# A change to a kernel

A Trainium2 kernel in raw Bass. Each change is traced through the code before it is run; then its result is given, and at the end why.

## The inputs

From the reference program:

~~~python
kernel_name = 'mk_flamingo_gated_d1_seqx_r2_0bf9e9'
~~~

The reference program's inputs, by name, type and shape:

~~~text
x: float32 [16, 256, 1024]
ctx_512: float32 [16, 256, 256]
g_xattn: float32 [1]
g_ffn: float32 [1]
L0_ffn_w_cls: float32 [64, 1024]
L0_ffn_bias: float32 [64]
L0_ffn_w_gate_up: float32 [32, 1024, 1024]
L0_ffn_w_down: float32 [32, 512, 1024]
~~~

## The kernel

This version passes the check below. Parts that the changes do not touch are left out, as marked.

~~~python
from contextlib import ExitStack
import concourse.bass as bass
from concourse import mybir
F32 = mybir.dt.float32
F16 = mybir.dt.float16
I32 = mybir.dt.int32
U32 = mybir.dt.uint32
ALU = mybir.AluOpType
ACT = mybir.ActivationFunctionType
AXX = mybir.AxisListType.X
P = 128
D = 32
G = 4
KV = 8
NH = G * KV
S = 256
T2 = S // P
H = NH * D
KB = H // P
NROUTED = 32
NALL = 64
TOPK = 8
CAP = 512
CT = CAP // P
# ... lines 25 to 29 left out
XS_SCALE = 64.0
C_SCALE = 16.0
W_SCALE = 256.0
A_SCALE = 32.0
# ... lines 34 to 40 stand in the diff
BLOCK_ORDER = (1, 2, 3, 0)
Y_BANK = (4, 0, 2, 4)
FREE = 2
Y_FREE = 8
class Tally:
    def __init__(self, engine, sem, base=0):
        self.engine, self.sem, self.base, self.n = engine, sem, base, 0
    def add(self, instruction):
        instruction.then_inc(self.sem, 1)
        self.n += 1
        return self.base + self.n
    def wait(self, value=None):
        self.engine.wait_ge(self.sem, self.base + self.n if value is None else value)
    def close(self, steps):
        assert self.n == steps, (self.n, steps)
def gated_block_kernel(nc, x, ctx_512, g_xattn, g_ffn, w_cls, bias, w_gate_up, w_down, out, nb=16, ne=NROUTED):
# ... lines 57 to 68 left out
    with ExitStack() as whole:
# ... lines 70 to 72 left out
        def sem(name):
            return whole.enter_context(nc.semaphore(name))
# ... lines 75 to 78 left out
        first = ExitStack()
        stack.append(first)
        x1 = sb("x1", [P, T2, H])
# ... lines 82 to 85 left out
        cx = sb("cx", [P, T2, KV, D])
        kd = sb("kd", [P, T2, KV, 96], F16)
# ... lines 88 to 91 left out
        xn = sb("xn", [P, T2, H])
# ... lines 93 to 98 left out
        x2 = sb("x2", [P, T2, H])
        xs = sb("xs", [P, T2, 2, H], F16)
        xt = sb("xt", [P, 2, T2, KB, P], F16)
        wc = sb("wc", [P, KB, 2, NALL], F16)
        stats = sb("stats", [P, 2, T2, 2, 6])
        mv = sb("mv", [P, 2, T2, 2])
        veps = sb("veps", [P, 2, T2])
        rstd = sb("rstd", [P, 2, T2])
        nmr = sb("nmr", [P, 2, T2])
# ... lines 108 to 117 left out
        iota_e = sb("iota_e", [P, NROUTED])
        slot0 = sb("slot0", [P, NROUTED])
        token = sb("token", [P, T2, TOPK])
# ... lines 121 to 130 left out
        topf = sb("topf", [P, T2, TOPK])
# ... lines 132 to 138 left out
        coef = sb("coef", [P, T2, NROUTED])
        pos = sb("pos", [P, T2, NROUTED])
        place = sb("place", [P, T2, NROUTED])
        carry = sb("carry", [P, NROUTED])
        hot = sb("hot", [P, T2, TOPK, NROUTED])
        pick = sb("pick", [P, 2, T2, TOPK, NROUTED])
        picked = sb("picked", [P, 2, T2 * TOPK])
        dest = sb("dest", [P, 2, T2 * TOPK], I32)
        entry = sb("entry", [P, 2, T2 * TOPK, 2], I32)
# ... lines 148 to 173 left out
        x1_in, cx_in, xr_in = sem("x1_in"), sem("cx_in"), sem("xr_in")
# ... lines 175 to 178 left out
        lists_out = [sem("lists_out0"), sem("lists_out1")]
# ... lines 180 to 189 left out
        pool_order = sem("pool_order")
# ... lines 191 to 199 left out
        khi_ready = sem("khi_ready")
        kd_ready = sem("kd_ready")
        x_full = sem("x_full")
# ... lines 203 to 209 left out
        x2_ready = sem("x2_ready")
        xhi_ready = sem("xhi_ready")
        xs_ready = sem("xs_ready")
# ... lines 213 to 218 stand in the diff
        gt_full, gt_free = sem("gt_full"), sem("gt_free")
        gu_full = sem("gu_full")
        sg_ready, a32_ready = sem("sg_ready"), sem("a32_ready")
        ahi_ready, alo_ready = sem("ahi_ready"), sem("alo_ready")
        y_full, y_free = sem("y_full"), sem("y_free")
        def on(b, lag):
            return not isinstance(b, int) or 0 <= b + lag < nb
        def at_step(b, n):
            return isinstance(b, int) and b == n
        def fills_of(step):
            lag = {"K": 1, "Q": 2, "M": 1, "X": -2, "L": -2, "C": -2}
# ... lines 230 to 234 left out
        def of_p(b, name):
            return nth_fill(b - 1, name)
# ... lines 237 to 257 left out
        def nth_norm1(b):
            return 2 * b - 2 + (max(0, 3 - b) if isinstance(b, int) else 0)
        def nth_norm2(b):
            return 2 * b + 5 - (max(0, b + 4 - nb) if isinstance(b, int) else 0)
        def loops(eng, step, hinted=None, lead=3):
            for b in range(-2, lead):
                step(b, b % 2)
            trips = (nb - 3 - lead) // 2
            with (nc.Fori(0, trips, engines=[hinted], hint_back_edge=True) if hinted else eng.Fori(0, trips)) as i:
                step(2 * i + lead, 1)
                step(2 * i + lead + 1, 0)
            for b in range(nb - 3, nb + 3):
# ... lines 270 to 275 stand in the diff
            step(0, 0, False)
            with eng.Fori(0, (ne - 4) // 2) as i:
                step(2 * i + 1, 1, False)
# ... lines 279 to 286 left out
        def _(sp):
            sp.dma_start(gates[:, 0:1], g_xattn.rearrange("(a b) -> a b", a=1).to_broadcast([P, 1])).then_inc(small_in, 16)
            sp.dma_start(gates[:, 1:2], g_ffn.rearrange("(a b) -> a b", a=1).to_broadcast([P, 1])).then_inc(small_in, 16)
            sp.dma_start(bias_b[:], bias.rearrange("(a b) -> a b", a=1).to_broadcast([P, NALL])).then_inc(small_in, 16)
# ... lines 291 to 293 left out
            def load_x(b):
                if not is_first(b):
                    sp.wait_ge(xq_ready, 2 * b)
                sp.dma_start(x1[:], x_v[b]).then_inc(x1_in, 16)
            def load_c(b):
                if not is_first(b):
                    sp.wait_ge(kd_ready, b)
                sp.dma_start(cx[:], c_v[b].rearrange("p t (k d) -> p t k d", d=D)).then_inc(cx_in, 16)
            def q_rows(b, par, hf):
                sp.wait_ge(qlo_ready, 4 * b + 2 * hf + 2)
                for c, src in ((0, qh), (1, qh), (2, ql)):
                    for g in range(G):
                        sp.dma_start(qs[32 * c:32 * c + 32, par, head(4 * hf, g):head(4 * hf, g) + 4, :],
                                     src[32 * g:32 * g + 32, hf]).then_inc(q_in[hf], 16)
            def load_v(b, par):
                if not (isinstance(b, int) and b < 2):
                    sp.wait_ge(v_full, 8 * (b - 1))
                for t in range(T2):
                    sp.dma_start(vf[:, par, t, :, 0:D],
                                 c_v[b][:, t].rearrange("p (k d) -> p k d", d=D)).then_inc(v_in, 16)
            def maxima_rows(b, par, hf):
# ... lines 315 to 317 left out
                for part in range(2):
                    sp.dma_start(qs[96 + part:97 + part, par, hs:hs + NH // 2, :],
                                 mrow[16 * part:16 * part + 16, hf, :]).then_inc(mrow_in[hf], 16)
# ... lines 321 to 324 left out
            def store_x2(b):
                sp.wait_ge(x2_ready, b + 1)
                sp.dma_start(o_v[b], x2[:]).then_inc(x2_out, 16)
            def store_pairs(b):
                sp.wait_ge(xs_ready, 2 * b + 2)
                sp.dma_start(pairs_v[b], xs[:].rearrange("p t a h -> p t (a h)")).then_inc(pairs_out, 16)
# ... lines 331 to 410 left out
        def _(pool):
            def const(ins):
                ins.then_inc(pool_order, 1)
                pool_n[0] += 1
                pool.wait_ge(pool_order, pool_n[0])
# ... lines 416 to 440 left out
            n0 = pool_n[0]
            def carry_wait(n):
                pool.wait_ge(pool_order, n0 + n)
                pool.tensor_tensor(spare[:, 2:3], spare[:, 3:4], spare[:, 3:4], ALU.mult).then_inc(pool_order, 1)
            def power(which, n):
                pool.wait_ge(var_ready, n)
                pool.tensor_tensor(rstd[:, which], veps[:, which], half[:], ALU.pow).then_inc(rstd_ready, 1)
            def norm1(b):
                power(0, nth_norm1(b))
            def norm2(b):
                power(1, nth_norm2(b))
            def low_q(b, k):
                taken, n = q_taken(b, f"Q{k}")
                pool.wait_ge(taken, n)
                pool.tensor_tensor(ql[:, k // 2, 2 * (k % 2):2 * (k % 2) + 2], qf[:, k % 2],
# ... lines 456 to 463 stand in the diff
            def scatter(b, par, n0, n1):
                if n0 == 0:
# ... lines 466 to 472 stand in the diff
                        in_=entry[:, par, n, :], in_offset=None, bounds_check=NROUTED * CAP - 1,
# ... lines 474 to 484 stand in the diff
                        norm2(b - 1)
                    if kv == 3 and at_step(b, nb):
# ... lines 487 to 499 stand in the diff
                        low_q(b + 2, 3)
            loops(pool, step, lead=5)
            for half_out in lists_out:
                pool.wait_ge(half_out, 8 * T2 * TOPK * nb)
            pool.memset(slots[:], 0).then_inc(stage1, 1)
            pool.wait_ge(stage1, 4)
            pool.wait_ge(pairs_out, 16 * nb)
            pool.wait_ge(x2_out, 16 * nb)
            pool.wait_ge(xg_clear, 1)
            n0 += carries(nb + 3)
            def gather(e, par):
# ... lines 511 to 513 left out
                carry_wait(e if isinstance(e, int) and e < 2 else (CT + 1) * (e - 2) + 2)
                for c in range(CT):
                    pool.indirect_dma_start(
                        out=xg[:, c].rearrange("p a h -> p (a h)"), out_offset=None, in_=pairs,
                        in_offset=bass.IndirectOffsetOnAxis(ap=gslots[:, par, c, 0:1].bitcast(U32), axis=0),
                        bounds_check=ntok - 1, oob_is_err=False).then_inc(first_in[c] if is_first(e) else gathered, 16)
            def add(e, par, last):
                pool.wait_ge(slots_in[par], 8 * e + 16 if par == 0 else 8 * (e + 1))
                if not is_first(e):
                    pool.wait_ge(added, 16 * CT * e)
                for i, c in enumerate(BLOCK_ORDER):
                    pool.wait_ge(y_free, 8 * e + 2 * (i + 1) + Y_FREE)
                    carry_wait((CT + 1) * e + i + 3 - (max(0, e + 3 - ne) if isinstance(e, int) else 0))
                    pool.indirect_dma_start(
                        out=o_rows, out_offset=bass.IndirectOffsetOnAxis(ap=slots[:, par, c, 0:1].bitcast(U32), axis=0),
                        in_=ys[:, c, :], in_offset=None, bounds_check=ntok - 1, oob_is_err=False,
                        compute_op=ALU.add).then_inc(added, 16)
# ... lines 531 to 539 left out
        def _(act):
            act.wait_ge(small_in, 64)
            act.activation(tgate[:], gates[:], ACT.Tanh).then_inc(setup_act, 1)
            act.activation(wcpair[:, 0, :], wcraw, ACT.Copy, scale=W_SCALE).then_inc(setup_act, 1)
            act.wait_ge(consts, 2)
            def norm_q(b, t):
                if t == 0:
                    act.wait_ge(nmr_ready, nth_norm1(b))
                    if not is_first(b):
# ... lines 549 to 569 stand in the diff
                act.activation(ks[0:96, par, 4 * u:4 * u + 4, :].rearrange("p k s -> p (k s)"), ps_x16[x][0:96, :],
                               ACT.Copy).then_inc(x_free[x], 1)
            def q_stack(b, k):
                act.wait_ge(x_full, of_q(b, f"Q{k}"))
                if k % 2 == 0 and not is_first(b):
                    act.wait_ge(q_in[k // 2], 192 * b)
                if not (is_first(b) and k < 2):
                    act.wait_ge(qlo_ready, 4 * b + k - 1)
                x = x_bank(f"Q{k}", b - 2)
                rows = ps_x[x].rearrange("p (k s) -> p k s", k=2)
                act.activation(qh[:, k // 2, 2 * (k % 2):2 * (k % 2) + 2], rows, ACT.Copy)
                act.activation(qf[:, k % 2], rows, ACT.Copy).then_inc(x_free[x], 1)
            def m_rows(b, hf):
                act.wait_ge(x_full, fill_m(b, hf))
                if not is_first(b):
                    act.wait_ge(mrow_in[hf], 32 * b)
                x = x_bank(f"M{hf}", step_p(b, f"M{hf}"))
                act.activation(mrow[:, hf, :], ps_x16[x][0:32, 0:S], ACT.Copy).then_inc(x_free[x], 1)
            def x_stack(b, u):
                act.wait_ge(x_full, of_r(b, f"X{u}"))
                x = x_bank(f"X{u}", step_r(b, f"X{u}"))
                act.activation(xt[:, u % 2, u // 2].rearrange("p k s -> p (k s)"), ps_x16[x],
                               ACT.Copy).then_inc(x_free[x], 1)
            def router_exp(b):
                act.wait_ge(lneg_ready, b + 1)
                for t in range(T2):
                    act.activation(lexp[:, t], lg[:, t], ACT.Exp, bias=lneg[:, t:t + 1],
                                   scale=1.0 / (XS_SCALE * W_SCALE)).then_inc(lexp_ready, 1)
            def exps(b, kv, tt):
# ... lines 599 to 601 left out
                for pr in range(2):
                    act.wait_ge(t_full, 32 * b + 4 * kv + 2 * tt + pr + 1)
                    act.activation(prob[:, u, 512 * pr:512 * pr + 512], ps_t[:, pr], ACT.Exp,
                                   scale=1.0 / (XS_SCALE * C_SCALE * float(D) ** 0.5)).then_inc(t_free, 1)
            def take_heads(b, kv):
# ... lines 607 to 610 left out
                act.activation(ot[:, kv % 2], ps_v, ACT.Copy).then_inc(v_free, 1)
            def gu_hi(e, j, h):
# ... lines 613 to 616 left out
                act.activation(wgu[:, j % 2, h, 0], wraw[:, j, h * HALF:(h + 1) * HALF], ACT.Copy,
                               scale=W_SCALE).then_inc(wgu_hi, 1)
            def dn_hi(e, n2):
                act.wait_ge(w_in[FB + n2], 32 * (e + 1))
                if not is_first(e):
                    act.wait_ge(y_full, 8 * e)
                act.activation(wdn[:, n2, 0], wraw[:, FB + n2], ACT.Copy, scale=W_SCALE).then_inc(wdn_hi, 1)
            def step(b, par):
                for kv in range(KV):
                    if on(b, 0):
# ... lines 627 to 660 stand in the diff
            act.wait_ge(lexp_ready, 2 * nb)
            act.activation(tgate[:, 0:1], tgate[:, 1:2], ACT.Copy).then_inc(stage1, 1)
            act.wait_ge(stage1, 4)
            act.activation(tgate[:, 0:1], tgate[:, 1:2], ACT.Copy).then_inc(y_free, Y_FREE)
            def silu(e, j):
# ... lines 666 to 668 left out
                act.activation(sg[:, j % 2], ps_gu[:, j % 2, 0], ACT.Silu, scale=1.0 / (XS_SCALE * W_SCALE)).then_inc(sg_ready, 1)
            def act_hi(e, j):
# ... lines 671 to 674 left out
                act.activation(apair[:, 0, j], a32[:, j % 2], ACT.Copy).then_inc(ahi_ready, 1)
            def y_out(e, par, i, n2):
# ... lines 677 to 680 left out
                act.activation(ys[:, c, n2 * 512:(n2 + 1) * 512], psum[:, Y_BANK[i] + n2, :], ACT.Copy,
                               scale=slots[:, par, c, 1:2].bitcast(F32)).then_inc(y_free, 1)
# ... lines 683 to 700 left out
        def _(dve):
            setup = Tally(dve, dve_order)
            def link(ins, tally):
                tally.add(ins)
                tally.wait()
            dve.wait_ge(setup_act, 2)
            dve.tensor_copy(tg_at[:], tgate[:, 0:1]).then_inc(setup_dve, 1)
            dve.tensor_scalar(tg_ff[:], tgate[:, 1:2], ROUTE_SCALE / (A_SCALE * W_SCALE), None, ALU.mult).then_inc(setup_dve, 1)
            dve.scalar_tensor_tensor(out=wcpair[:, 1, :], in0=wcraw, scalar=W_SCALE, in1=wcpair[:, 0, :],
                                     op0=ALU.mult, op1=ALU.subtract).then_inc(setup_dve, 1)
            for u in range(2):
                dve.wait_ge(wc_t, u + 1)
                dve.tensor_copy(wc[:, :, u, :], ps_x16[0][:, 0:KB * NALL].rearrange("p (k e) -> p k e", k=KB)).then_inc(setup_dve, 1)
            dve.wait_ge(consts, 2)
# ... lines 715 to 724 stand in the diff
                    tally.add(dve.bn_aggr(mv[:, which, t], stats[:, which, t]))
                tally.wait()
                scale = XS_SCALE ** -2
                dve.tensor_scalar(veps[:, which], mv[:, which, :, 1], scale, LN_EPS * scale, ALU.mult, ALU.add).then_inc(var_ready, 1)
            def norm_shift(which, n):
# ... lines 730 to 738 stand in the diff
                                         in0=cx[:].rearrange("p t k d -> p (t k) d"), scalar=C_SCALE,
                                         in1=kd[:, :, :, 0:D].rearrange("p t k d -> p (t k) d"),
                                         op0=ALU.mult, op1=ALU.subtract).then_inc(kd_ready, 1)
            def maxima(b, kv, t):
                for pr in range(2):
                    n = 32 * b + 4 * kv + 2 * t + pr
                    dve.wait_ge(s_full, n + 1)
                    if kv % 4 == 0 and t == 0 and pr == 0 and not is_first(b):
# ... lines 747 to 750 left out
            def max_pairs(b, hf, tally):
                dve.wait_ge(s_free, 32 * b + 16 * (hf + 1))
                if not is_first(b):
                    dve.wait_ge(x_full, fill_m(b - 1, hf))
                src = mx[:, :, hf * 16:hf * 16 + 16]
                link(dve.tensor_scalar(mpair[:, hf, :, 0, :], src, -1.0 / M_SCALE, None, ALU.mult), tally)
                dve.scalar_tensor_tensor(out=mpair[:, hf, :, 1, :], in0=src, scalar=-1.0 / M_SCALE,
                                         in1=mpair[:, hf, :, 0, :], op0=ALU.mult, op1=ALU.subtract).then_inc(mpair_ready, 1)
            def heads_out(b, kv, tally):
                dve.wait_ge(o_full, 8 * b + kv + 1)
                link(dve.reciprocal(recip[:], ps_o[:, :, :, D]), tally)
                dve.tensor_tensor(at[:, :, G * kv:G * kv + G, :], ps_o[:, :, :, 0:D],
                                  recip[:].unsqueeze(3).to_broadcast([P, T2, G, D]), ALU.mult).then_inc(o_free, 1)
            def residual(b, tally):
                dve.wait_ge(xr_in, 16 * (b + 1))
                dve.wait_ge(o_free, 8 * (b + 1))
                if not is_first(b):
                    dve.wait_ge(x2_out, 16 * b)
                    dve.wait_ge(xs_ready, 2 * b)
# ... lines 770 to 778 stand in the diff
            def bc(ap, shape):
                return ap.to_broadcast(shape)
            def router_a(b, tally):
                x = x_bank("L", step_r(b, "L"))
                dve.wait_ge(x_full, of_r(b, "L"))
                dve.tensor_reduce(lg[:], ps_x[x][:, 0:2 * T2 * NALL].rearrange("p (t a e) -> p t e a", t=T2, a=2),
                                  AXX, ALU.add).then_inc(x_free[x], 1)
                dve.wait_ge(x_free[x], before("L", step_r(b, "L")) + 1)
                link(dve.tensor_reduce(lmax[:], lg[:], AXX, ALU.max), tally)
                dve.tensor_scalar(lneg[:], lmax[:], -1.0 / (XS_SCALE * W_SCALE), None, ALU.mult).then_inc(lneg_ready, 1)
            def router_b(b, tally):
                dve.wait_ge(lexp_ready, 2 * b + 2)
                link(dve.tensor_reduce(lsum[:], lexp[:], AXX, ALU.add), tally)
                link(dve.reciprocal(lrec[:], lsum[:]), tally)
                link(dve.tensor_tensor(score[:], lexp[:], bc(lrec[:].unsqueeze(2), [P, T2, NALL]), ALU.mult), tally)
                link(dve.tensor_tensor(biased[:], score[:], bc(bias_b[:].unsqueeze(1), [P, T2, NALL]), ALU.add), tally)
                carry_wait(tally)
# ... lines 796 to 801 stand in the diff
                    tally.add(dve.match_replace(left[:, t], top[:, t], biased[:, t], -1e30))
                tally.wait()
                dve.tensor_tensor(mask[:], left[:], biased[:], ALU.not_equal).then_inc(mask_ready, 1)
                tally.add(dve.tensor_copy(topf[:], topi[:]))
            def router_w(b, tally):
                dve.wait_ge(mask_ready, b + 1)
                tally.wait()
# ... lines 809 to 818 stand in the diff
                link(dve.tensor_tensor(wzero[:], wzero[:], wrec[:], ALU.mult), tally)
                link(dve.tensor_scalar(wzero[:], wzero[:], ROUTE_SCALE, 1.0, ALU.mult, ALU.add), tally)
                link(dve.scalar_tensor_tensor(out=wfac[:, :, 0], in0=wzero[:, :, 0], scalar=tg_ff[:], in1=wrec[:, :, 0],
                                              op0=ALU.mult, op1=ALU.mult), tally)
                link(dve.tensor_tensor(coef[:], wsel[:, :, 0:NROUTED], bc(wfac[:], [P, T2, NROUTED]), ALU.mult), tally)
            def positions(b, tally):
                x = x_bank("C", step_r(b, "C"))
                dve.wait_ge(x_full, of_r(b, "C"))
# ... lines 827 to 837 stand in the diff
            def entries_b(b, par, tally):
                tally.wait()
                link(dve.tensor_reduce(picked[:], pick[:].rearrange("p w t k e -> p w (t k) e"), AXX, ALU.add), tally)
                if not (isinstance(b, int) and b < 2):
                    dve.wait_ge(lists_out[par], 8 * T2 * TOPK * (b - par))
                tally.add(dve.tensor_scalar(dest[:, par], picked[:, 0], NO_SLOT, None, ALU.add))
                tally.add(dve.tensor_copy(entry[:, par, :, 1].bitcast(F32), picked[:, 1]))
# ... lines 845 to 854 stand in the diff
                return orders(3) + own(3) * (b - 3)
            def gu_lo(e, j, h):
                dve.wait_ge(wgu_hi, 2 * FB * e + 2 * j + h + 1)
                dve.scalar_tensor_tensor(out=wgu[:, j % 2, h, 1], in0=wraw[:, j, h * HALF:(h + 1) * HALF], scalar=W_SCALE,
                                         in1=wgu[:, j % 2, h, 0], op0=ALU.mult, op1=ALU.subtract).then_inc(wgu_lo, 1)
            def dn_lo(e, n2):
                dve.wait_ge(wdn_hi, 2 * e + n2 + 1)
                dve.scalar_tensor_tensor(out=wdn[:, n2, 1], in0=wraw[:, FB + n2], scalar=W_SCALE, in1=wdn[:, n2, 0],
                                         op0=ALU.mult, op1=ALU.subtract).then_inc(wdn_lo, 1)
            def step(b, par):
                tally = Tally(dve, dve_order, orders(b))
                def scored(kv, t):
                    if kv == 0 and on(b, 0):
                        maxima(b, KV - 1, t)
                    if kv > 0 and on(b, 1):
# ... lines 870 to 887 stand in the diff
                    if kv >= 3 and on(b, 0):
# ... lines 889 to 912 stand in the diff
                        dve.wait_ge(v_full, 8 * nb)
                        dve.memset(xg[:], 0.0).then_inc(xg_clear, 1)
                tally.close(own(b))
            loops(dve, step, mybir.EngineType.DVE)
            dve.wait_ge(x_free[x_bank("C", nb + 1)], before("C", nb + 1) + 1)
# ... lines 918 to 922 left out
            def take_t(e, u):
                c, part = u // 2, u % 2
# ... lines 925 to 927 left out
            def gate_up(e, j):
# ... lines 929 to 933 left out
                dve.scalar_tensor_tensor(out=a32[:, j % 2], in0=ps_gu[:, j % 2, 1],
                                         scalar=A_SCALE / (XS_SCALE * W_SCALE), in1=sg[:, j % 2],
                                         op0=ALU.mult, op1=ALU.mult).then_inc(a32_ready, 1)
# ... lines 937 to 959 left out
        def _(pe):
# ... lines 961 to 975 left out
            def k_transpose(b, u):
                pe.wait_ge(kd_ready, b + 1)
                px = take_bank(f"K{u}", b - 1)
                for k in range(4):
                    for t in range(T2):
                        mm = pe.transpose(px[0:96, k * S + t * P:k * S + (t + 1) * P], kd[:, t, 4 * u + k, 0:96], ident[:])
                mm.then_inc(x_full, 1)
# ... lines 983 to 1047 left out
            def x_transpose(b, u):
# ... lines 1049 to 1053 left out
                mm.then_inc(x_full, 1)
            def logits(b):
# ... lines 1056 to 1065 left out
                mm.then_inc(x_full, 1)
            def counts(b):
# ... lines 1068 to 1076 left out
                pe.matmul(px[:, 2 * n:3 * n], ones[:], m1, start=False, stop=True).then_inc(x_full, 1)
            def step(b, par):
# ... lines 1079 to 1085 left out
                        values(b - 1, 1 - par, kv + KV - 2, u)
                    if kv >= 2 and on(b, 0):
                        values(b, par, kv - 2, u)
                for kv in range(KV):
# ... lines 1090 to 1097 stand in the diff
                    if on(b, 0):
                        scores_t(b, par, kv, 1)
                    scored(kv, 1)
                    if kv < 3 and on(b, -1):
                        o_transpose(b - 1, kv + KV - 3)
                    if kv >= 3 and on(b, 0):
                        o_transpose(b, kv - 3)
                    valued(kv, 1)
                    if kv == 1 and on(b, 0):
# ... lines 1107 to 1112 stand in the diff
                        m_transpose(b + 1, 0)
                    if kv == 6 and on(b, -2):
                        counts(b - 2)
# ... lines 1116 to 1120 left out
            pe.wait_ge(x_free[x_bank("C", nb + 1)], before("C", nb + 1) + 1)
            pe.transpose(ps_x16[1][0:32, 0:P], ident[:, 0:32], ident[:]).then_inc(stage1, 1)
            def t_rows(e, u, skipped=0):
                c, part = u // 2, u % 2
# ... lines 1125 to 1244 left out
~~~

## The check

Each version is built for the chip and then run in the instruction-level simulator with its race detector on. The run must end, and the outputs must be finite and agree with the reference within bounds. A version can fail by a data race, a semaphore race, a deadlock, NaN or inf, wrong values, a read of memory that it has not written, or a refusal by the build. The simulator fills memory that was never written with NaN and refuses most reads of bytes that still belong to an earlier tile.

## Change 1, to the kernel above

~~~diff
--- before.py
+++ after.py
@@ -34,7 +34,7 @@
 M_SCALE = 32768.0
 VW = 2 * D
 NO_SLOT = float(1 << 20)
-FILLS = ["K0", "X1", "M1", "X2", "X3", "K1", "Q0", "L", "Q1", "M0", "Q2", "C", "Q3", "X0"]
+FILLS = ["K0", "X1", "K1", "M1", "X2", "X3", "Q0", "L", "Q1", "M0", "Q2", "C", "Q3", "X0"]
 Q_SLOT = {3: 0, 4: 1, 6: 2}
 CHUNKS = FB + 2
 HALF = 1024
@@ -213,6 +213,7 @@
         lneg_ready, lexp_ready = sem("lneg_ready"), sem("lexp_ready")
         mask_ready = sem("mask_ready")
         entry_ready = sem("entry_ready")
+        list_ready = sem("list_ready")
         stage1 = sem("stage1")
         wgu_hi, wgu_lo = sem("wgu_hi"), sem("wgu_lo")
         wdn_hi, wdn_lo = sem("wdn_hi"), sem("wdn_lo")
@@ -270,6 +271,8 @@
                 step(b, b % 2)
         def early(b):
             return isinstance(b, int) and b >= nb
+        def on_pool(b):
+            return not (isinstance(b, int) and b >= nb - 3)
         def is_first(b):
             return isinstance(b, int) and b == 0
         def loops2(eng, step):
@@ -456,8 +459,39 @@
                                    qh[:, k // 2, 2 * (k % 2):2 * (k % 2) + 2], ALU.subtract).then_inc(qlo_ready, 1)
             def carries(b):
                 if isinstance(b, int):
-                    return sum(on(i, -3) + (4 * on(i, -3) + 3 * on(i, -4)) * (not early(i)) for i in range(-2, b))
-                return carries(5) + 8 * (b - 5)
+                    return sum(on(i, -3) + (4 * on(i, -3) + 3 * on(i, -4) + N_LIST * on(i, -3)) * (not early(i))
+                               for i in range(-2, b))
+                return carries(5) + (8 + N_LIST) * (b - 5)
+            N_LIST = 11
+            def lists_of(b, par, part):
+                first = carries(b + 3) + (3 if on(b, -1) else 0) - (0 if part == 2 or not on(b, -1) else 2 - part)
+                n = [n0 + first + (0, 3, 8)[part]]
+                def link(ins):
+                    ins.then_inc(pool_order, 1)
+                    n[0] += 1
+                    pool.wait_ge(pool_order, n[0])
+                sums = pick[:].rearrange("p w t k e -> p (w t k) e")
+                picked_t = picked[:].rearrange("p w n -> p (w n)").unsqueeze(2)
+                if part == 0:
+                    pool.wait_ge(list_ready, b + 1)
+                    link(pool.tensor_tensor(hot[:].rearrange("p t k e -> p (t k) e"),
+                                            iota_e[:].unsqueeze(1).to_broadcast([P, T2 * TOPK, NROUTED]),
+                                            topf[:].rearrange("p t k -> p (t k)").unsqueeze(2).to_broadcast([P, T2 * TOPK, NROUTED]),
+                                            ALU.is_equal))
+                    for w, src in ((0, place), (1, coef)):
+                        link(pool.tensor_tensor(pick[:, w], hot[:], src[:].unsqueeze(2).to_broadcast([P, T2, TOPK, NROUTED]),
+                                                ALU.mult))
+                elif part == 1:
+                    for half_e in (16, 8, 4, 2):
+                        link(pool.tensor_tensor(sums[:, :, 0:half_e], sums[:, :, 0:half_e], sums[:, :, half_e:2 * half_e], ALU.add))
+                    link(pool.tensor_tensor(picked_t, sums[:, :, 0:1], sums[:, :, 1:2], ALU.add))
+                else:
+                    if not (isinstance(b, int) and b < 2):
+                        pool.wait_ge(lists_out[par], 8 * T2 * TOPK * (b - par))
+                    link(pool.tensor_scalar(dest[:, par], picked[:, 0], NO_SLOT, None, ALU.add))
+                    link(pool.tensor_copy(entry[:, par, :, 1].bitcast(F32), picked[:, 1]))
+                    link(pool.tensor_copy(entry[:, par, :, 0], token[:].rearrange("p t k -> p (t k)")))
+                    pool.tensor_scalar(token[:], token[:], float(S), None, ALU.add).then_inc(entry_ready, 1)
             def paced(b, kv, n):
                 pool.wait_ge(v_full, 8 * b + kv - 2)
                 carry_wait(carries(b) + n)
@@ -466,7 +500,7 @@
                     if is_first(b):
                         pool.wait_ge(lists_set, 16)
                     pool.wait_ge(entry_ready, b + 1)
-                    carry_wait(carries(b + 3) + 3 * (on(b, -1) and not early(b + 3 if isinstance(b, int) else b)))
+                    carry_wait(carries(b + 3) + (3 * on(b, -1) + N_LIST) * on_pool(b))
                 for n in range(n0, min(n1, T2 * TOPK)):
                     pool.indirect_dma_start(
                         out=lists, out_offset=bass.IndirectOffsetOnAxis(ap=dest[:, par, n:n + 1].bitcast(U32), axis=0),
@@ -474,11 +508,17 @@
                         oob_is_err=False).then_inc(lists_out[par], 16)
             def step(b, par):
                 for kv in range(KV):
-                    if kv == 0 and on(b, 2):
+                    if kv < 3 and on(b, -4) and not early(b):
+                        if kv == 1 and on(b, 2):
+                            norm1(b + 2)
+                        paced(b, kv, kv + (0, 0, 3)[kv] + (0, 0, 0)[kv])
+                        scatter(b - 4, par, 10 + 2 * kv, 12 + 2 * kv)
+                    elif kv == 1 and on(b, 2):
                         norm1(b + 2)
-                    if kv < 3 and on(b, -4) and not early(b):
-                        paced(b, kv, kv)
-                        scatter(b - 4, par, 10 + 2 * kv, 12 + 2 * kv)
+                    if on(b, -3) and not early(b) and kv in (1, 2, 3):
+                        lists_of(b - 3, 1 - par, kv - 1)
+                    if kv == 4 and on(b, -1) and not early(b):
+                        norm2(b - 1)
                     if kv == 2 and at_step(b, nb):
                         scatter(b - 3, 1 - par, 0, 10)
                     if kv == 3 and on(b, -1) and early(b):
@@ -487,13 +527,11 @@
                         scatter(b - 3, 1 - par, 10, T2 * TOPK)
                     elif kv >= 3 and on(b, -3) and not at_step(b, nb):
                         if kv > 3 and not early(b):
-                            paced(b, kv, kv if on(b, -4) else kv - 3)
+                            paced(b, kv, kv + N_LIST if on(b, -4) else kv - 3 + N_LIST)
                         if at_step(b, nb - 1) or early(b):
                             scatter(b - 3, 1 - par, 3 * kv - 9, 3 * kv - 6 if kv < KV - 1 else T2 * TOPK)
                         else:
                             scatter(b - 3, 1 - par, 2 * kv - 6, 2 * kv - 4)
-                    if kv == 3 and on(b, -1) and not early(b):
-                        norm2(b - 1)
                     if kv in Q_SLOT and on(b, 2):
                         low_q(b + 2, Q_SLOT[kv])
                     if kv == 7 and on(b, 2):
@@ -549,21 +587,21 @@
                         act.wait_ge(x_full, of_q(b - 1, "Q3"))
                 act.activation(xq[:, t], x1[:, t], ACT.Identity, scale=rstd[:, 0, t:t + 1],
                                bias=nmr[:, 0, t:t + 1]).then_inc(xq_ready, 1)
-            def hi_k(b):
-                act.wait_ge(cx_in, 16 * (b + 1))
-                if not is_first(b):
-                    act.wait_ge(x_full, of_p(b - 1, "K1"))
-                for c in (0, 2):
-                    act.activation(kd[:, :, :, c * D:(c + 1) * D], cx[:], ACT.Copy, scale=C_SCALE).then_inc(khi_ready, 1)
-            def hi_x(b, t):
-                if t == 0:
+            def hi_k(b, c):
+                if c == 0:
+                    act.wait_ge(cx_in, 16 * (b + 1))
+                    if not is_first(b):
+                        act.wait_ge(x_full, of_p(b - 1, "K1"))
+                act.activation(kd[:, :, :, c * D:(c + 1) * D], cx[:], ACT.Copy, scale=C_SCALE).then_inc(khi_ready, 1)
+            def hi_x(b, t, c):
+                if t == 0 and c == 0:
                     act.wait_ge(nmr_ready, nth_norm2(b))
                     if not is_first(b):
                         act.wait_ge(x_full, of_r(b - 1, "X3"))
                         act.wait_ge(pairs_out, 16 * b)
-                for to in (xs[:, t, 0, :], xn[:, t]):
-                    act.activation(to, x2[:, t], ACT.Identity, scale=rstd[:, 1, t:t + 1],
-                                   bias=nmr[:, 1, t:t + 1]).then_inc(xhi_ready, 1)
+                to = xn[:, t] if c else xs[:, t, 0, :]
+                act.activation(to, x2[:, t], ACT.Identity, scale=rstd[:, 1, t:t + 1],
+                               bias=nmr[:, 1, t:t + 1]).then_inc(xhi_ready, 1)
             def k_stack(b, par, u):
                 act.wait_ge(x_full, of_p(b, f"K{u}"))
                 x = x_bank(f"K{u}", b - 1)
@@ -627,34 +665,49 @@
                         exps(b, kv, 0)
                     if kv == 0 and on(b, -2):
                         x_stack(b - 2, 0)
-                    if kv in (0, 3) and on(b, 1):
-                        k_stack(b + 1, 1 - par, kv // 3)
-                    if kv in Q_SLOT and on(b, 2):
-                        q_stack(b + 2, Q_SLOT[kv])
+                    if kv in (0, 1) and on(b, 1):
+                        k_stack(b + 1, 1 - par, kv)
+                    if kv == 2 and on(b, 2):
+                        norm_q(b + 2, 0)
+                    if kv == 3 and on(b, -2):
+                        x_stack(b - 2, 3)
+                    if kv == 4 and on(b, 2):
+                        hi_k(b + 2, 0)
+                        q_stack(b + 2, 1)
                     if kv == 5 and on(b, -1):
-                        hi_x(b - 1, 0)
+                        hi_x(b - 1, 0, 0)
+                    if kv == 5 and on(b, 2):
+                        hi_k(b + 2, 2)
+                    if kv == 6 and on(b, 1):
+                        m_rows(b + 1, 0)
+                    if kv == 6 and on(b, 2):
+                        q_stack(b + 2, 2)
+                    if kv == 7 and on(b, -1):
+                        hi_x(b - 1, 1, 1)
                     if on(b, 0):
                         exps(b, kv, 1)
                     if kv < 2 and on(b, -1):
                         take_heads(b - 1, kv + KV - 2)
                     if kv >= 2 and on(b, 0):
                         take_heads(b, kv - 2)
+                    if kv == 0 and on(b, -2):
+                        x_stack(b - 2, 1)
+                    if kv == 1 and on(b, 0):
+                        m_rows(b, 1)
+                    if kv == 1 and on(b, -2):
+                        x_stack(b - 2, 2)
+                    if kv == 2 and on(b, 2):
+                        norm_q(b + 2, 1)
+                    if kv == 3 and on(b, 2):
+                        q_stack(b + 2, 0)
+                    if kv == 4 and on(b, -2):
+                        router_exp(b - 2)
+                    if kv == 5 and on(b, -1):
+                        hi_x(b - 1, 0, 1)
+                    if kv == 6 and on(b, -1):
+                        hi_x(b - 1, 1, 0)
                     if kv == 7 and on(b, 2):
                         q_stack(b + 2, 3)
-                    if kv in (1, 2) and on(b, 2):
-                        norm_q(b + 2, kv - 1)
-                    if kv == 1 and on(b, 0):
-                        m_rows(b, 1)
-                    if kv < 3 and on(b, -2):
-                        x_stack(b - 2, kv + 1)
-                    if kv == 4 and on(b, -2):
-                        router_exp(b - 2)
-                    if kv == 5 and on(b, 1):
-                        m_rows(b + 1, 0)
-                    if kv == 5 and on(b, -1):
-                        hi_x(b - 1, 1)
-                    if kv == 3 and on(b, 2):
-                        hi_k(b + 2)
                     if kv >= 4 and at_step(b, nb + 2):
                         gu_hi(0, (kv - 4) // 2, kv % 2)
             loops(act, step, mybir.EngineType.Activation)
@@ -715,10 +768,10 @@
             dve.wait_ge(setup_dve, 5)
             def carry_wait(tally):
                 tally.add(dve.memset(spare[:, 0:1], 0.0))
-            def norm_stats(src, which, tally):
-                for t in range(T2):
-                    for c in range(2):
-                        tally.add(dve.bn_stats(stats[:, which, t, c], src[:, t, 512 * c:512 * c + 512]))
+            def norm_stats(src, which, t, tally):
+                for c in range(2):
+                    tally.add(dve.bn_stats(stats[:, which, t, c], src[:, t, 512 * c:512 * c + 512]))
+            def norm_var(which, tally):
                 tally.wait()
                 carry_wait(tally)
                 for t in range(T2):
@@ -730,9 +783,9 @@
                 dve.wait_ge(rstd_ready, n)
                 dve.scalar_tensor_tensor(out=nmr[:, which], in0=mv[:, which, :, 0], scalar=-1.0, in1=rstd[:, which],
                                          op0=ALU.mult, op1=ALU.mult).then_inc(nmr_ready, 1)
-            def stats_q(b, tally):
+            def stats_q(b, t, tally):
                 dve.wait_ge(x1_in, 16 * (b + 1))
-                norm_stats(x1, 0, tally)
+                norm_stats(x1, 0, t, tally)
             def low_k(b):
                 dve.wait_ge(khi_ready, 2 * b + 2)
                 dve.scalar_tensor_tensor(out=kd[:, :, :, D:2 * D].rearrange("p t k d -> p (t k) d"),
@@ -770,9 +823,9 @@
                 dve.scalar_tensor_tensor(out=x2[:].rearrange("p t h -> p (t h)"), in0=at[:].rearrange("p t h d -> p (t h d)"),
                                          scalar=tg_at[:], in1=xr[:].rearrange("p t h -> p (t h)"),
                                          op0=ALU.mult, op1=ALU.add).then_inc(x2_ready, 1)
-            def stats_x(b, tally):
+            def stats_x(b, t, tally):
                 dve.wait_ge(x2_ready, b + 1)
-                norm_stats(x2, 1, tally)
+                norm_stats(x2, 1, t, tally)
             def low_x(b, t):
                 dve.wait_ge(xhi_ready, 4 * b + 2 * t + 2)
                 dve.tensor_tensor(xs[:, t, 1], xn[:, t], xs[:, t, 0], ALU.subtract).then_inc(xs_ready, 1)
@@ -796,6 +849,10 @@
                 for t in range(T2):
                     tally.add(dve.max(top[:, t], biased[:, t]))
                 tally.wait()
+            def router_i(b, tally):
+                if not is_first(b):
+                    dve.wait_ge(entry_ready, b)
+                tally.wait()
                 carry_wait(tally)
                 for t in range(T2):
                     tally.add(dve.max_index(topi[:, t], top[:, t], biased[:, t]))
@@ -809,10 +866,6 @@
                 link(dve.tensor_tensor(wsel[:], score[:], mask[:], ALU.mult), tally)
                 tally.add(dve.tensor_reduce(wsum[:, :, 0], wsel[:], AXX, ALU.add))
                 tally.add(dve.tensor_reduce(wzero[:, :, 0], wsel[:, :, NROUTED:], AXX, ALU.add))
-                tally.add(dve.tensor_tensor(hot[:].rearrange("p t k e -> p (t k) e"),
-                                            bc(iota_e[:].unsqueeze(1), [P, T2 * TOPK, NROUTED]),
-                                            bc(topf[:].rearrange("p t k -> p (t k)").unsqueeze(2), [P, T2 * TOPK, NROUTED]),
-                                            ALU.is_equal))
                 tally.wait()
                 link(dve.tensor_scalar(wsum[:], wsum[:], ROUTE_EPS, None, ALU.add), tally)
                 link(dve.reciprocal(wrec[:], wsum[:]), tally)
@@ -827,11 +880,20 @@
                 px = ps_x[x][:, 0:3 * NROUTED].rearrange("p (t e) -> p t e", t=3)
                 link(dve.tensor_tensor(pos[:], px[:, 0:2], bc(carry[:].unsqueeze(1), [P, T2, NROUTED]), ALU.add), tally)
                 dve.tensor_tensor(carry[:], px[:, 2], carry[:], ALU.add).then_inc(x_free[x], 1)
-            def entries_a(b, tally):
                 tally.wait()
                 link(dve.tensor_tensor(place[:], pos[:], bc(slot0[:].unsqueeze(1), [P, T2, NROUTED]), ALU.add), tally)
-                link(dve.scalar_tensor_tensor(out=place[:], in0=pos[:], scalar=float(CAP), in1=place[:],
-                                              op0=ALU.is_lt, op1=ALU.mult), tally)
+                dve.scalar_tensor_tensor(out=place[:], in0=pos[:], scalar=float(CAP), in1=place[:],
+                                         op0=ALU.is_lt, op1=ALU.mult).then_inc(list_ready, 1)
+            def entries_a(b, tally):
+                dve.wait_ge(list_ready, b + 1)
+                if not on_pool(b - 1):
+                    tally.wait()
+                else:
+                    dve.wait_ge(entry_ready, b)
+                link(dve.tensor_tensor(hot[:].rearrange("p t k e -> p (t k) e"),
+                                       bc(iota_e[:].unsqueeze(1), [P, T2 * TOPK, NROUTED]),
+                                       bc(topf[:].rearrange("p t k -> p (t k)").unsqueeze(2), [P, T2 * TOPK, NROUTED]),
+                                       ALU.is_equal), tally)
                 for w, src in ((0, place), (1, coef)):
                     for t in range(T2):
                         tally.add(dve.tensor_tensor(pick[:, w, t], hot[:, t], bc(src[:, t].unsqueeze(1), [P, TOPK, NROUTED]), ALU.mult))
@@ -845,10 +907,10 @@
                 link(dve.tensor_copy(entry[:, par, :, 0], token[:].rearrange("p t k -> p (t k)")), tally)
                 dve.tensor_scalar(token[:], token[:], float(S), None, ALU.add).then_inc(entry_ready, 1)
                 dve.wait_ge(entry_ready, b + 1)
-            N_A, N_PAIRS, N_OUT, N_R1, N_R2, N_R3 = 7, 1, 1, 7, 25, 10
+            N_A, N_PAIRS, N_OUT, N_R1, N_R2, N_R3 = 7, 1, 1, 7, 25, 9
             def own(b):
                 return (N_A * on(b, 2) + N_PAIRS * (on(b, 0) + on(b, 1)) + N_OUT * (3 * on(b, -1) + 5 * on(b, 0))
-                        + N_R1 * on(b, -1) + N_R2 * on(b, -2) + N_R3 * on(b, -3))
+                        + N_R1 * on(b, -1) + N_R2 * on(b, -2) + N_R3 * (on(b, -3) and early(b)))
             def orders(b):
                 if isinstance(b, int):
                     return sum(own(i) for i in range(-2, b))
@@ -870,18 +932,24 @@
                         maxima(b + 1, kv - 1, t)
                 for kv in range(KV):
                     scored(kv, 0)
-                    if kv == 0 and on(b, 2):
-                        stats_q(b + 2, tally)
+                    if kv == 0 and early(b) and on(b, -3):
+                        entries_a(b - 3, tally)
+                        entries_b(b - 3, 1 - par, tally)
+                    if kv < 2 and on(b, 2):
+                        stats_q(b + 2, kv, tally)
                     if kv == 1 and on(b, 2):
-                        norm_shift(0, nth_norm1(b + 2))
-                    if kv == (0 if early(b) else 1) and on(b, -3):
-                        entries_a(b - 3, tally)
+                        norm_var(0, tally)
                     if kv == 3 and on(b, -1):
-                        stats_x(b - 1, tally)
+                        stats_x(b - 1, 0, tally)
                     if kv == 4 and on(b, -1):
-                        norm_shift(1, nth_norm2(b - 1))
-                    if kv == 6 and on(b, -1):
-                        low_x(b - 1, 0)
+                        norm_var(1, tally)
+                    if kv == 4 and on(b, -2):
+                        router_a(b - 2, tally)
+                    if kv == 6 and on(b, -2):
+                        router_i(b - 2, tally)
+                    if kv == 7 and on(b, -2):
+                        router_w(b - 2, tally)
+                        positions(b - 2, tally)
                     scored(kv, 1)
                     if kv < 3 and on(b, -1):
                         heads_out(b - 1, kv + KV - 3, tally)
@@ -889,24 +957,22 @@
                         heads_out(b, kv - 3, tally)
                     if kv == 0 and on(b, 0):
                         max_pairs(b, 1, tally)
-                    if kv == (0 if early(b) else 2) and on(b, -3):
-                        entries_b(b - 3, 1 - par, tally)
+                    if kv == 1 and on(b, 2):
+                        norm_shift(0, nth_norm1(b + 2))
                     if kv == 2 and on(b, -1):
                         residual(b - 1, tally)
-                    if kv == 3 and on(b, -2):
-                        router_a(b - 2, tally)
+                    if kv == 3 and on(b, -1):
+                        stats_x(b - 1, 1, tally)
                     if kv == 4 and on(b, 1):
                         max_pairs(b + 1, 0, tally)
-                    if kv == 4 and on(b, 2):
+                    if kv == 4 and on(b, -1):
+                        norm_shift(1, nth_norm2(b - 1))
+                    if kv == 5 and on(b, 2):
                         low_k(b + 2)
                     if kv == 5 and on(b, -2):
                         router_b(b - 2, tally)
-                    if kv == 6 and on(b, -1):
-                        low_x(b - 1, 1)
-                    if kv == 6 and on(b, -2):
-                        positions(b - 2, tally)
-                    if kv == 7 and on(b, -2):
-                        router_w(b - 2, tally)
+                    if kv >= 6 and on(b, -1):
+                        low_x(b - 1, kv - 6)
                     if kv >= 4 and at_step(b, nb + 2):
                         gu_lo(0, (kv - 4) // 2, kv % 2)
                     if kv == 0 and at_step(b, nb + 1):
@@ -1090,8 +1156,8 @@
                     if on(b, 0):
                         scores_t(b, par, kv, 0)
                     scored(kv, 0)
-                    if kv in (0, 3) and on(b, 1):
-                        k_transpose(b + 1, kv // 3)
+                    if kv == 0 and on(b, 1):
+                        k_transpose(b + 1, 0)
                     if kv in Q_SLOT and on(b, 2):
                         q_transpose(b + 2, Q_SLOT[kv])
                     valued(kv, 0)
@@ -1107,6 +1173,8 @@
                         m_transpose(b, 1)
                     if kv in (0, 1, 2) and on(b, -2):
                         x_transpose(b - 2, kv + 1)
+                    if kv == 0 and on(b, 1):
+                        k_transpose(b + 1, 1)
                     if kv == 3 and on(b, -2):
                         logits(b - 2)
                     if kv == 5 and on(b, 1):
~~~

### Trace

1. Hunks, in order.
 - FILLS: K1 moves from index 5 to 2, so M1, X2, X3 become 3, 4, 5.
 - A new semaphore `list_ready` and a new predicate `on_pool`.
 - Pool: `carries` gains `N_LIST = 11`; new `lists_of` touches `hot`, `pick`, `picked`, `dest`, `entry`, `token`, `pool_order`, `entry_ready`; `scatter`, `paced`, `norm1`, `norm2` get new counts or places.
 - ACT: `hi_k` and `hi_x` are split by `c`; the step is reordered.
 - DVE: norm statistics are split by `t`; `router_i` is split off; `hot` leaves `router_w`; the `place` work moves into `positions`; `entries_a`/`entries_b` run only in early steps; N_R3 goes from 10 to 9.
 - PE: K1's transpose moves to kv 0.

2. FILLS against the engines. PE order in a step is K0 (kv 0, first half), X1, K1 (kv 0, late), M1, X2 (kv 1), X3 (kv 2), Q0, L, Q1, M0, Q2, C. That equals the new list as far as it is printed. ACT drains X0, K0, X1, K1, M1, X2, X3, Q0, Q1, M0, Q2, Q3, the same order; DVE drains L at kv 4 and C at kv 7. The body of `x_bank` is left out. The order agrees.

3. DVE counts. `norm_stats` twice gives 4, and `norm_var` gives 1 + 2, so 7 = N_A = N_R1. For N_R2: lmax 1; `router_b` 4 + 1 + 2; `router_i` 1 + 4 + 1; `router_w` 1 + 2 + 6 = 9; `positions` 2 (`pos`, first `place`). The sum is 1 + 7 + 6 + 9 + 2 = 25, as declared. N_R3: hot 1, pick 4, picked 1, dest and two entry copies 3, which is 9. `tally.close` holds, and early-only counting matches the call under `early(b) and on(b, -3)`.

4. Does DVE overwrite `topf`, `coef` or `place` while Pool still reads them? `router_i` has `dve.wait_ge(entry_ready, b)`, and Pool raises `entry_ready` for block b-1 from its last list instruction, after waits on everything before it. `router_w` and `positions` follow in DVE's program. In the other direction, `list_ready` comes from the last `place` write, and `coef` and `topf` were waited for earlier through the tally. The handover at block nb-3 = 13 has `dve.wait_ge(entry_ready, b)` in `entries_a`, since `on_pool(12)` is true; this also orders `token`, `hot` and the two engines' increments of `entry_ready`. These buffers are guarded across engines.

5. `norm1` on Pool at kv 1 waits for `var_ready` from DVE's `norm_var` at kv 1 first half; DVE's `norm_shift` follows in the second half. `norm2` sits likewise at kv 4. `hi_k(b+2, 2)` on ACT at kv 5 first half precedes `low_k` at kv 5 second half. `hi_x` writes parts in the order (t0 c0), (t0 c1), (t1 c0), (t1 c1), so `xhi_ready` 4b+2 and 4b+4 keep their meaning for `low_x`. No cycle shows in these pairs.

6. `pool_order` totals. `lists_of` has 3 + 5 + 3 = 11 links. A steady step has three `paced` at kv 0..2, one carry in `scatter`, four `paced` at kv 4..7, and 11 links: 19 = 8 + N_LIST. The totals per step are right; the values inside a step need their own count.

7. Hand run of a full step, with c = carries(b) increments before it.
 - kv 0: `paced(b, 0, 0)` waits c and raises to c+1.
 - kv 1: `paced(b, 1, 1)` waits c+1 and raises to c+2. Then `lists_of(b - 3, 1 - par, 0)` issues three links, raising to c+5.
 - kv 2: `paced(b, 2, 2 + 3)` waits c+5 and raises to c+6; part 1 raises to c+11.
 - kv 3: part 2 raises to c+14; the scatter carry waits c + 3 + 11 = c+14 and raises to c+15.
 - kv 4: `paced` waits c + 4 + 11 = c+15.
 Every `carry_wait` is exact.

8. What base does `lists_of` itself use? `first = carries(b + 3) + (3 if on(b, -1) else 0) - (0 if part == 2 or not on(b, -1) else 2 - part)`, plus `(0, 3, 8)[part]`. With a preceding block, part 0 gives c + 3 - 2 + 0 = c+1, where the count on entry is c+2. Part 1 gives c + 3 - 1 + 3 = c+5, where the count is c+6. Part 2 gives c + 3 + 8 = c+11, which is exact. Parts 0 and 1 are therefore one low.

9. The first list, block 0 at step 3, has `on(0, -1)` false, so nothing is added or subtracted, and no `paced` runs at kv < 3. Its bases are c, c+3, c+8, all exact. The fault starts at block 1, step 4 (still in the unrolled part), and repeats through block nb-4.

10. Consequence at block 1, part 0. The `hot` instruction will raise `pool_order` to c+3. `link` sets n to c+2 and waits for `pool_order >= c+2`, which the `paced` carry of kv 1 alone satisfies. The next instruction, `pool.tensor_tensor(pick[:, w], hot[:], ...)`, reads `hot` with no completed-wait on its writer. After it, the wait is c+3, which covers `hot` only one instruction too late.

11. Part 1 has the same lag. The first tree add writes `sums[:, :, 0:16]` and raises to c+7, but its link waits for c+6. The second add reads `sums[:, :, 0:8]` and `8:16`, just written, and writes `0:8`. Each later add, and the final write of `picked`, likewise waits only for the one before its producer.

12. Could something else order them? No other instruction stands between consecutive links. Each Q7 core handles its own 16 partitions, and these operands stay within partitions, so silicon values might survive. The Trainium skill's GPSIMD page says completion of an instruction gates only what waits on its semaphore and does not hold back the next Pool instruction. Thus queue order supplies no completion edge for a detector that goes by semaphores. The kernel's own Pool chains, `const` and `carry_wait`, wait on the exact count before touching the same bytes again.

13. Part 2 and the scatter. The first `dest` link reads `picked`, whose writer raised c+11. Part 1's last link waited only for c+10, and part 2 has no wait on `pool_order` before its first instruction; its `lists_out` wait concerns DMAs. So `picked` into `dest` is a further unordered pair. The scatter itself is covered by `entry_ready` and the c+14 wait.

14. Ranking. The waits are too low rather than too high, so nothing stalls on them, and the totals close. The unordered write and read of `hot` on Pool at block 1 occurs on every schedule and is met before the `sums` and `picked` pairs. The forecast is a data race; the remaining doubt is whether same-engine Pool pairs on the same partitions are counted as ordered.

Verdict before the run: it fails with a data race (chance of passing: 9 in 100).

### Result

The version was refused by the build.

~~~text
AssertionError: tensor_tensor on nc.gpsimd: is_equal with in0 dt.float32, in1 dt.float32 and out dt.float32 has no Pool-engine datapath: with a floating-point out the Pool engine runs only pow, or add, subtract and mult on floating-point inputs (neuron-cc: NCC_IBIR766 "the Pool engine only supports pow/add/subtract/mult for float TensorTensor", or NCC_IXCG966 / NCC_IXCG083 when in0 is a 32- or 64-bit integer); use nc.vector.tensor_tensor
  line 539, in _: loops(pool, step, lead=5)
  line 265, in loops: step(b, b % 2)
  line 519, in step: lists_of(b - 3, 1 - par, kv - 1)
  line 477, in lists_of: link(pool.tensor_tensor(hot[:].rearrange("p t k e -> p (t k) e"),
~~~

## Trying a fix

The build refuses a `tensor_tensor` with `is_equal` and floating-point output on Pool. All three dtypes in the message belong to the first instruction of `lists_of`, which the change moved from `router_w`; the build never reached the race that steps 8 to 13 found. A repair can build `hot` on DVE before `list_ready` and leave the products, sums and entries on Pool. `router_w` serves: `router_i` has already waited for Pool's previous list, and `tally.wait()` follows. `entries_a` can then reuse `hot`. Pool's links become 2 + 5 + 3 = 10, with part offsets 0, 2 and 7; kv 2's `paced` count becomes c + 4. N_R2 becomes 26 and N_R3 8. The same patch sets the preceding carries to 2, 3 and 3, where the change supplied 1, 2 and 3.

~~~diff
--- before.py
+++ after.py
@@ -463,8 +463,8 @@
                                for i in range(-2, b))
                 return carries(5) + (8 + N_LIST) * (b - 5)
-            N_LIST = 11
+            N_LIST = 10
             def lists_of(b, par, part):
-                first = carries(b + 3) + (3 if on(b, -1) else 0) - (0 if part == 2 or not on(b, -1) else 2 - part)
-                n = [n0 + first + (0, 3, 8)[part]]
+                first = carries(b + 3) + ((2, 3, 3)[part] if on(b, -1) else 0)
+                n = [n0 + first + (0, 2, 7)[part]]
                 def link(ins):
                     ins.then_inc(pool_order, 1)
@@ -475,8 +475,4 @@
                 if part == 0:
                     pool.wait_ge(list_ready, b + 1)
-                    link(pool.tensor_tensor(hot[:].rearrange("p t k e -> p (t k) e"),
-                                            iota_e[:].unsqueeze(1).to_broadcast([P, T2 * TOPK, NROUTED]),
-                                            topf[:].rearrange("p t k -> p (t k)").unsqueeze(2).to_broadcast([P, T2 * TOPK, NROUTED]),
-                                            ALU.is_equal))
                     for w, src in ((0, place), (1, coef)):
                         link(pool.tensor_tensor(pick[:, w], hot[:], src[:].unsqueeze(2).to_broadcast([P, T2, TOPK, NROUTED]),
@@ -512,5 +508,5 @@
                         if kv == 1 and on(b, 2):
                             norm1(b + 2)
-                        paced(b, kv, kv + (0, 0, 3)[kv] + (0, 0, 0)[kv])
+                        paced(b, kv, kv + (0, 0, 2)[kv])
                         scatter(b - 4, par, 10 + 2 * kv, 12 + 2 * kv)
                     elif kv == 1 and on(b, 2):
@@ -867,4 +863,8 @@
                 tally.add(dve.tensor_reduce(wsum[:, :, 0], wsel[:], AXX, ALU.add))
                 tally.add(dve.tensor_reduce(wzero[:, :, 0], wsel[:, :, NROUTED:], AXX, ALU.add))
+                tally.add(dve.tensor_tensor(hot[:].rearrange("p t k e -> p (t k) e"),
+                                            bc(iota_e[:].unsqueeze(1), [P, T2 * TOPK, NROUTED]),
+                                            bc(topf[:].rearrange("p t k -> p (t k)").unsqueeze(2), [P, T2 * TOPK, NROUTED]),
+                                            ALU.is_equal))
                 tally.wait()
                 link(dve.tensor_scalar(wsum[:], wsum[:], ROUTE_EPS, None, ALU.add), tally)
@@ -891,8 +891,4 @@
                 else:
                     dve.wait_ge(entry_ready, b)
-                link(dve.tensor_tensor(hot[:].rearrange("p t k e -> p (t k) e"),
-                                       bc(iota_e[:].unsqueeze(1), [P, T2 * TOPK, NROUTED]),
-                                       bc(topf[:].rearrange("p t k -> p (t k)").unsqueeze(2), [P, T2 * TOPK, NROUTED]),
-                                       ALU.is_equal), tally)
                 for w, src in ((0, place), (1, coef)):
                     for t in range(T2):
@@ -908,5 +904,5 @@
                 dve.tensor_scalar(token[:], token[:], float(S), None, ALU.add).then_inc(entry_ready, 1)
                 dve.wait_ge(entry_ready, b + 1)
-            N_A, N_PAIRS, N_OUT, N_R1, N_R2, N_R3 = 7, 1, 1, 7, 25, 9
+            N_A, N_PAIRS, N_OUT, N_R1, N_R2, N_R3 = 7, 1, 1, 7, 26, 8
             def own(b):
                 return (N_A * on(b, 2) + N_PAIRS * (on(b, 0) + on(b, 1)) + N_OUT * (3 * on(b, -1) + 5 * on(b, 0))
~~~

The refused comparison now runs on DVE, where the passing kernel had it, and its completed write precedes `list_ready`. Pool's full step totals 8 + 10, and every link waits for its own instruction. The remaining risks are a refusal of another Pool operation, such as the integer-output `tensor_scalar`, and a wait in the reordered engine steps that the first refusal hid. The recount favours a pass, but much of the change has not yet run. Chance of passing: 62 in 100.

The patched version passed the check.

The run confirms that the build accepts the patched lines and that the whole check passes, though the patched version was not run on a chip. The patch cures the fault and gives up one part of the move: the comparison that makes `hot` stays on DVE, while the products, sums and entries run on Pool. The corrected link bases came in the same patch, so no run tested them alone.

## Why change 1 failed

The rule that decides the case comes from the message: with a floating-point output, a Pool `tensor_tensor` runs only `pow`, or add, subtract and mult on floating-point inputs. `hot`, `iota_e` and `topf` are made by `sb` without a dtype, so a comparison of them falls outside it. No wait or count plays a part. In the passing kernel the comparison was protected simply by being on DVE.

On a chip. The build refuses this version, so no program exists and nothing reaches a chip.

The trace in hindsight. No step tested whether each new Pool instruction is legal. Step 10 takes "The `hot` instruction will raise `pool_order` to c+3" as given, and step 7 counts its increment; that `ALU.is_equal` may run on Pool was assumed. The diff shows this instruction leaving `dve` for `pool`, while the Pool `tensor_tensor` calls printed for the passing kernel use only mult, pow and subtract. That was the prompt to check the operation.

Step 14 is false in ranking the race as met first on every schedule: the build ends before any schedule exists.

The counts of steps 8 to 13 hold on a recount. Whether the checker would report a race there was not run. The patched version lacks this lag. With a preceding block, its parts start from c+2, c+5 and c+10, all exact, and the last link of part 1 waits for c+10, the count of the write of `picked`, before `dest` is formed. Its links total 2 + 5 + 3 = 10, equal to N_LIST.

To carry over. When a change moves an instruction from DVE to Pool, check its ALU operation and dtypes against what Pool accepts before counting semaphores: by the message, a `tensor_tensor` with floating-point output there runs only pow, or add, subtract and mult on floating-point inputs, so a `tensor_tensor` comparison with such an output is refused there, and the message points to `nc.vector.tensor_tensor`.
